# A change to a kernel

A Trainium2 kernel in raw Bass. Each change is traced through the code before it is run; then its result is given, and at the end why.

## The reference

~~~python
import numpy as np
import jax
import jax.numpy as jnp
def _softmax(x, axis=-1):
    return jax.nn.softmax(x, axis=axis)
def _gelu(x):
    return jax.nn.gelu(x, approximate=True)
def _silu(x):
    return jax.nn.silu(x)
def _sigmoid(x):
    return jax.nn.sigmoid(x)
def _layernorm(x, axis=-1, eps=1e-05):
    m = jnp.mean(x, axis=axis, keepdims=True)
    v = jnp.var(x, axis=axis, keepdims=True)
    return (x - m) / jnp.sqrt(v + eps)
def _scatter_add(tgt, idx, src, axis=0):
    return tgt.at[idx].add(src)
def _segment_sum(src, seg, n):
    return jax.ops.segment_sum(src, seg, n)
kernel_name = 'mk_adaln_d1_jaxref_r8_0cb672'
def setup_inputs(seed: int=0):
    np.random.seed(seed)
    _w = jnp.asarray
    def _L0_attn_setup():
        import jax, jax.numpy as jnp
        import numpy as np
        HEADS = 8
        BLOCK = 32
        key = jax.random.key(seed)
        ks = jax.random.split(key, 4)
        b, n, d, f = (4, 512, 128, 128)
        x = jax.random.normal(ks[0], (b, n, d), dtype=jnp.float32)
        w_qkv = jax.random.normal(ks[1], (3 * d, d), dtype=jnp.float32) * d ** (-0.5)
        w_out = jax.random.normal(ks[2], (d, d), dtype=jnp.float32) * d ** (-0.5)
        b_out = jnp.zeros((d,), dtype=jnp.float32)
        proj = jax.random.normal(ks[3], (HEADS, d // HEADS, f), dtype=jnp.float32) * (d // HEADS) ** (-0.5)
        return {'x': x, 'w_qkv': w_qkv, 'w_out': w_out, 'b_out': b_out, 'proj': proj}
    _L0_attn_in = _L0_attn_setup()
    def _L0_ffn_setup():
        import jax, jax.numpy as jnp
        import numpy as np
        E, D, F, GATE_DIM = (8, 128, 512, 16)
        B, T = (2, 256)
        key = jax.random.key(seed)
        ks = jax.random.split(key, 7)
        s = 0.02
        return {'hidden_states': jax.random.normal(ks[0], (B, T, D), dtype=jnp.float32), 'w_red': jax.random.normal(ks[1], (D, GATE_DIM), dtype=jnp.float32) * s, 'wg': jax.random.normal(ks[2], (E, GATE_DIM), dtype=jnp.float32), 'w1': jax.random.normal(ks[3], (E, D, F), dtype=jnp.float32) * s, 'b1': jax.random.normal(ks[4], (E, F), dtype=jnp.float32) * s, 'w2': jax.random.normal(ks[5], (E, F, D), dtype=jnp.float32) * s, 'b2': jax.random.normal(ks[6], (E, D), dtype=jnp.float32) * s}
    _L0_ffn_in = _L0_ffn_setup()
    _L0_c = _w((lambda *s: np.random.randn(*s).astype(np.float32) * 0.05)(4, 128))
    _L0_wmod = _w((lambda *s: np.random.randn(*s).astype(np.float32) * 0.05)(128, 6 * 128) * 128 ** (-0.5))
    _d = {'L0_attn_x': _L0_attn_in['x'], 'L0_attn_w_qkv': _L0_attn_in['w_qkv'], 'L0_attn_w_out': _L0_attn_in['w_out'], 'L0_attn_b_out': _L0_attn_in['b_out'], 'L0_attn_proj': _L0_attn_in['proj'], 'L0_ffn_w_red': _L0_ffn_in['w_red'], 'L0_ffn_wg': _L0_ffn_in['wg'], 'L0_ffn_w1': _L0_ffn_in['w1'], 'L0_ffn_b1': _L0_ffn_in['b1'], 'L0_ffn_w2': _L0_ffn_in['w2'], 'L0_ffn_b2': _L0_ffn_in['b2'], 'L0_c': _L0_c, 'L0_wmod': _L0_wmod}
    _x0 = _d['L0_attn_x']
    _d['L0_attn_x'] = jax.random.normal(jax.random.fold_in(jax.random.key(seed), 1), (4, 1024, 128), dtype=_x0.dtype)
    del _x0
    return _d
def reference(L0_attn_x, L0_attn_w_qkv, L0_attn_w_out, L0_attn_b_out, L0_attn_proj, L0_ffn_w_red, L0_ffn_wg, L0_ffn_w1, L0_ffn_b1, L0_ffn_w2, L0_ffn_b2, L0_c, L0_wmod):
    def _L0_attn_ref(x, w_qkv, w_out, b_out, proj):
        import jax, jax.numpy as jnp
        import numpy as np
        HEADS = 8
        BLOCK = 32
        b, n, d = x.shape
        h = HEADS
        hd = d // h
        nb = n // BLOCK
        qkv = x @ w_qkv.T
        q, k, v = jnp.split(qkv, 3, axis=-1)
        def to_blocks(t):
            return t.reshape(b, n, h, hd).transpose(0, 2, 1, 3).reshape(b, h, nb, BLOCK, hd)
        q, k, v = (to_blocks(q), to_blocks(k), to_blocks(v))
        qp = jax.nn.elu(jnp.einsum('bhcsd,hdf->bhcsf', q, proj)) + 1.0
        kp = jax.nn.elu(jnp.einsum('bhcsd,hdf->bhcsf', k, proj)) + 1.0
        kv = jnp.einsum('bhcsf,bhcsd->bhcfd', kp, v)
        num = jnp.einsum('bhcsf,bhcfd->bhcsd', qp, kv)
        ksum = kp.sum(axis=3)
        z = 1.0 / (jnp.einsum('bhcsf,bhcf->bhcs', qp, ksum) + 1e-08)
        out = num * z[..., None]
        out = out.reshape(b, h, n, hd).transpose(0, 2, 1, 3).reshape(b, n, d)
        return out @ w_out.T + b_out
    def _L0_ffn_ref(hidden_states, w_red, wg, w1, b1, w2, b2):
        import jax, jax.numpy as jnp
        import numpy as np
        E, D, F, GATE_DIM = (8, 128, 512, 16)
        B, T = (2, 256)
        b, t, c = hidden_states.shape
        x = hidden_states.reshape(-1, c)
        red = x @ w_red
        wg_n = wg / jnp.maximum(jnp.linalg.norm(wg, axis=1, keepdims=True), 0.0001)
        logits = red @ wg_n.T
        gates = jax.nn.softmax(logits, axis=1)
        idx = jnp.argmax(gates, axis=1)
        scores = jnp.take_along_axis(gates, idx[:, None], axis=1)
        h = jax.nn.gelu(jnp.einsum('td,edf->etf', x, w1) + b1[:, None, :], approximate=False)
        y = jnp.einsum('etf,efd->etd', h, w2) + b2[:, None, :]
        out = jnp.take_along_axis(y, idx[None, :, None], axis=0)[0]
        out = out * scores
        return out.reshape(b, t, c)
    x = L0_attn_x
    mod = (_silu(L0_c) @ L0_wmod).reshape(L0_c.shape[0], 6, 1, -1)
    sa, ca, ga, sb, cb, gb = (mod[:, 0], mod[:, 1], mod[:, 2], mod[:, 3], mod[:, 4], mod[:, 5])
    ga = (2 * (ga >= 0) - 1) * jnp.maximum(jnp.abs(ga), 0.25)
    gb = (2 * (gb >= 0) - 1) * jnp.maximum(jnp.abs(gb), 0.25)
    h = _layernorm(x, axis=-1) * (1 + ca) + sa
    x = x + ga * _L0_attn_ref(h, L0_attn_w_qkv, L0_attn_w_out, L0_attn_b_out, L0_attn_proj)
    h = _layernorm(x, axis=-1) * (1 + cb) + sb
    x = x + gb * _L0_ffn_ref(h, L0_ffn_w_red, L0_ffn_wg, L0_ffn_w1, L0_ffn_b1, L0_ffn_w2, L0_ffn_b2)
    return x
_drawn_inputs = setup_inputs
def setup_inputs(seed=0):
    import zlib
    import numpy as np
    out = dict(_drawn_inputs(seed))
    spreads = {'L0_attn_b_out': (0.0, 0.341)}
    factors = {'L0_attn_proj': 8.0,
     'L0_ffn_w_red': 8.0,
     'L0_ffn_wg': 8.0,
     'L0_ffn_w1': 8.0,
     'L0_ffn_b1': 8.0,
     'L0_ffn_w2': 8.0,
     'L0_ffn_b2': 23.641}
    for name, (base, spread) in spreads.items():
        noise = np.random.default_rng([zlib.crc32(name.encode()), seed]).standard_normal(out[name].shape)
        drawn = base * np.exp(spread * noise) if base else spread * noise
        out[name] = jnp.asarray(drawn.astype(out[name].dtype))
    for name, factor in factors.items():
        out[name] = (out[name] * factor).astype(out[name].dtype)
    return out
~~~

## The kernel

This version passes the check below. Parts that the changes do not touch are left out, as marked.

~~~python
from contextlib import ExitStack
import concourse.bass as bass
from concourse import mybir
P = 128
ALU = mybir.AluOpType
ACT = mybir.ActivationFunctionType
AX = mybir.AxisListType
F32 = mybir.dt.float32
F32R = mybir.dt.float32r
BF16 = mybir.dt.bfloat16
I32 = mybir.dt.int32
EPS = 1e-5
def adaln_kernel(nc, x, w_qkv, w_out, b_out, proj, w_red, wg, w1, b1_t, w2, b2, c_cols, wmod, out):
    B, N, D = x.shape
    H, HD, FEAT = proj.shape
    E, _, F = w1.shape
    GD = w_red.shape[1]
    T = B * N
    NT = T // P
    TG = 4
    GT = TG * P
    NG = T // GT
    GB_ = N // GT
    BLK = 32
    NC = P // BLK
    VW = HD + 1
    HH = H // 2
    FC = F // P
    REGION = T + P
# ... lines 30 to 36 stand in the diff
    LATE = SLOTS - EARLY
    EARLY_TILES = EARLY_G * TG
    WHOLE = SLOTS // RING * RING
# ... lines 40 to 45 stand in the diff
    of = out.rearrange("b n d -> (b n) d")
    sorted_rows = nc.dram_tensor("sorted_rows", [DUMMY + P, R], F32, kind="Internal").ap()
    ctx = ExitStack()
    with ctx:
        def sb(name, shape, dt=F32):
            return ctx.enter_context(nc.sbuf_tensor(name, shape, dt))
        def sem(name):
            return ctx.enter_context(nc.semaphore(name))
# ... lines 54 to 70 left out
        mod_bc = sb("mod_bc", [P, B, 4, D])
# ... lines 72 to 82 left out
        ident = sb("ident", [P, P])
        before = sb("before", [P, P], BF16)
        ones_b = sb("ones_b", [P, P], BF16)
# ... lines 86 to 92 stand in the diff
        ln2_ve = sb("ln2_ve", [P, TG])
        neg_half = sb("neg_half", [P, TG])
        ln1_rs = sb("ln1_rs", [P, TG])
# ... lines 96 to 122 left out
        pick = sb("pick", [P, TG, E], BF16)
        carry = sb("carry", [P, E])
        posf = sb("posf", [P, TG, E])
# ... lines 126 to 132 left out
        def rec_of(g):
            if isinstance(g, int):
                return rec[:, g % RECS, :].rearrange("p (t r) -> p t r", t=TG)
            return rec[:, bass.ds(g % RECS, 1), :].rearrange("p a (t r) -> p (a t) r", t=TG)
        def pos_of(g):
            return pos[:, bass.ds(g % RECS, 1), :].rearrange("p a t -> p (a t)")
# ... lines 139 to 145 stand in the diff
        full = sb("full", [P, E, NT])
        nt = sb("nt", [P, E])
# ... lines 148 to 168 left out
        rin = sb("rin", [P, RING, R])
# ... lines 170 to 176 left out
        y1 = sb("y1", [P, 2, D])
        y2 = sb("y2", [P, 2, D])
# ... lines 179 to 181 left out
        ps = ctx.enter_context(nc.psum_tensor("ps", [P, 8, 512], F32))
        x_ps = [ps[:, 2 * i:2 * i + 2, :] for i in range(2)]
        a_ps = ps[:, 4, 0:GT // NC]
# ... lines 185 to 190 stand in the diff
            return ps[:, 4 if s_early or b % 2 == 0 else 6, 0:D]
        m_ps = ps[:, 7, :]
        o_ps_last = ps[:, 7, 0:TG * NC * VW]
        l_attn = sem("l_attn"); l_mod = sem("l_mod"); l_c = sem("l_c"); l_gate = sem("l_gate"); l_x0 = sem("l_x0"); l_x = sem("l_x")
        l_exp = sem("l_exp")
        c_pool = sem("c_pool"); c_tri = sem("c_tri"); c_dve = sem("c_dve"); c_mix = sem("c_mix"); c_exp = sem("c_exp"); set_silu = sem("set_silu")
# ... lines 197 to 205 left out
        s_on = sem("s_on"); s_ot = sem("s_ot"); s_x2 = sem("s_x2"); s_ln2 = sem("s_ln2"); s_h2 = sem("s_h2")
        s_rt = sem("s_rt"); s_pick = sem("s_pick"); s_sc = sem("s_sc"); s_lgd = sem("s_lgd"); s_ps = sem("s_ps"); s_pos = sem("s_pos")
        s_hi = sem("s_hi"); s_lo = sem("s_lo"); s_vs = sem("s_vs"); s_nh = sem("s_nh"); s_lgs = sem("s_lgs"); s_ids = sem("s_ids"); s_xc = sem("s_xc"); s_nm = sem("s_nm"); s_gs = sem("s_gs"); s_pr = sem("s_pr"); f_s = sem("f_s"); seq_pool = sem("seq_pool"); seq_dve = sem("seq_dve"); s_rs1 = sem("s_rs1"); s_rs2 = sem("s_rs2"); s_tab = sem("s_tab"); s_cr = sem("s_cr"); s_table = sem("s_table"); s_ta = sem("s_ta"); s_tail = sem("s_tail")
        f_in = [sem(f"f_in{b}") for b in range(RING)]
        f_t = sem("f_t"); f_table = sem("f_table"); f_ts = sem("f_ts"); f_w = sem("f_w"); f_wa = sem("f_wa"); f_m = sem("f_m"); f_oa = sem("f_oa"); s_early = sem("s_early"); s_th = sem("s_th"); f_h = sem("f_h"); f_g = sem("f_g")
        f_y = sem("f_y"); f_yd = sem("f_yd");
        f_out = [sem(f"f_out{b}") for b in range(RING)]
# ... lines 213 to 219 stand in the diff
            sp.dma_start(proj_bd[:, 0, :], proj.rearrange("h k f -> (h k) f")).then_inc(l_attn, 16)
            xt = xf.rearrange("(t p) d -> p t d", p=P)
            sp.dma_start(x_all[:, 0:TG, :], xt[:, 0:TG, :]).then_inc(l_x0, 16)
            sp.dma_start(cT[:, :], c_cols).then_inc(l_c, 16)
            sp.dma_start(wmod_sb[:, :], wmod).then_inc(l_mod, 16)
            sp.dma_start(wo_sb[:, :], w_out).then_inc(l_gate, 16)
            sp.dma_start(bout_bc[:, :], b_out.rearrange("(a d) -> a d", a=1).partition_broadcast(P)).then_inc(l_gate, 16)
            sp.dma_start(wred_sb[:, :], w_red).then_inc(l_gate, 16)
            sp.dma_start(wg_sb[:, :], wg).then_inc(l_gate, 16)
            sp.dma_start(x_all[:, TG:NT, :], xt[:, TG:NT, :]).then_inc(l_x, 16)
            by_expert = w1b2[:, :].rearrange("p (e f) -> p e f", e=E)
            sp.dma_start(by_expert[:, :, 0:F], w1.rearrange("e d f -> d e f")).then_inc(l_exp, 16)
            sp.dma_start(w2_sb[:, :].rearrange("p (e c d) -> p e c d", e=E, c=FC),
                         w2.rearrange("e (c p) d -> p e c d", p=P)).then_inc(l_exp, 16)
# ... lines 234 to 240 stand in the diff
                return sp.value_load(row_i[0:1, s:s + 1], min_val=0, max_val=DUMMY)
            def load_slot(s, b):
                row = sp.value_load(row_i[0:1, bass.ds(s, 1)], min_val=0, max_val=DUMMY)
                sp.dma_start(rin[:, b, :], sorted_rows[bass.ds(row, P), :]).then_inc(f_in[b], 16)
            def reload_slot(s, b):
                sp.wait_ge(f_yd, s - RING + 1)
                load_slot(s, b)
            sp.wait_ge(s_early, 1)
            rows = [row_of(s) for s in range(RING)]
            for i in range(RECS):
                sp.wait_ge(s_scat[i], 16 * TG * ((EARLY_G - i + RECS - 1) // RECS))
            for s, row in enumerate(rows):
                fetch(s, row)
            for s in range(RING, RING + RING // 2):
                reload_slot(s, s % RING)
            sp.wait_ge(s_table, 1)
            for e in range(PADS_SP):
                pad_region(sp, e)
# ... lines 259 to 271 stand in the diff
            for s in range(WHOLE, SLOTS):
                reload_slot(s, s % RING)
        @block.gpsimd
        def _(pool):
            g_ = nc.gpsimd
            g_.memset(ident[:, :], 0.0).then_inc(c_pool, 1)
            g_.memset(ones_b[:, :], 1.0).then_inc(c_pool, 1)
            g_.memset(blk_mask[:, :, :], 1.0).then_inc(c_pool, 1)
            g_.memset(neg_half[:, :], -0.5)
            g_.memset(tri[:, :, :], 1.0).then_inc(c_tri, 1)
# ... lines 282 to 297 left out
            g_.affine_select(out=blk_mask[:, :, :], in_=blk_mask[:, :, :], compare_op=ALU.is_ge, fill=0.0,
                             base=0, pattern=[[-BLK, NC], [0, VW]], channel_multiplier=1).then_inc(c_pool, 1)
# ... lines 300 to 325 left out
            def setup_rows():
                pool.wait_ge(set_mod, 1)
                pool.wait_ge(set_turn, 1)
                g_.tensor_tensor(wo_g[:, :, :], woT[:, :].unsqueeze(1).broadcast_to([P, B, P]), mod_bc[:, :, 0, :],
                                 ALU.mult).then_inc(set_wog, 1)
                pool.wait_ge(set_wog, 1)
                pool.wait_ge(l_gate, 64)
                g_.tensor_tensor(mod_bc[:, :, 0, :], mod_bc[:, :, 0, :],
                                 bout_bc[:, :].unsqueeze(1).broadcast_to([P, B, D]), ALU.mult).then_inc(set_bout, 1)
# ... lines 335 to 337 left out
            def residual_base(g, first):
# ... lines 339 to 341 left out
                if not first:
                    pool.wait_ge(s_x2, g)
                g_.tensor_tensor(xb[:, :, :], x_all[:, bass.ds(g * TG, TG), :],
                                 mod_bc[:, bass.ds(g // GB_, 1), 0, :].broadcast_to([P, TG, D]), ALU.add).then_inc(s_xb, 1)
            def split_lo(g):
                pool.wait_ge(s_hi, g + 1)
                g_.tensor_tensor(hT_lo[:, bass.ds(g % 2, 1), :].rearrange("p a n -> p (a n)"), hT[:, :],
                                 hT_hi[:, bass.ds(g % 2, 1), :].rearrange("p a n -> p (a n)").bitcast(F32), ALU.subtract).then_inc(s_lo, 1)
            def norm2_scale(g, first):
                pool.wait_ge(s_rs2, g + 1)
                pool.wait_ge(s_nh, g + 1)
                g_.tensor_tensor(h2[:, :, :], h2[:, :, :], ln2_rs[:, :].unsqueeze(2).broadcast_to([P, TG, D]), ALU.mult).then_inc(s_nm, 1)
                pool.wait_ge(s_nm, g + 1)
                if not first:
                    pool.wait_ge(s_h2t, g)
                g_.tensor_tensor(h2m_of(g), h2[:, :, :], mod_bc[:, bass.ds(g // GB_, 1), 1, :].broadcast_to([P, TG, D]),
                                 ALU.add).then_inc(s_h2, 1)
# ... lines 359 to 366 stand in the diff
                    pool.wait_ge(s_pos, g + 1)
                    pool.wait_ge(s_gbs, g + 1)
                    pool.wait_ge(s_ids, g + 1)
                    pool.wait_ge(s_h2, g + 1)
                for t in tiles:
                    g_.indirect_dma_start(out=sorted_rows[:, :],
                                          out_offset=bass.IndirectOffsetOnAxis(ap=pos[:, g % RECS, t:t + 1], axis=0),
                                          in_=rec[:, g % RECS, t * R:(t + 1) * R], in_offset=None).then_inc(s_scat[g % RECS], 16)
            def step(g, nxt=False, prev=False, prev2=False, prev3=False, firstp=False, firstp2=False):
# ... lines 376 to 392 left out
                if prev3:
                    scatter(g - 3, [3])
                if isinstance(g, int) and g == 0:
# ... lines 396 to 401 stand in the diff
            split_lo(0)
            step(0, nxt=True)
            step(1, nxt=True, prev=True, firstp=True)
            step(2, nxt=True, prev=True, prev2=True, firstp2=True)
            for g in range(3, NG - 1):
                step(g, nxt=True, prev=True, prev2=True, prev3=True)
            step(NG - 1, prev=True, prev2=True, prev3=True)
            def put_early(s):
                wait_then(f_yd, s + 1)
                g_.indirect_dma_start(out=of[:, :], out_offset=bass.IndirectOffsetOnAxis(ap=tok_early[:, s:s + 1], axis=0),
                                      in_=yo_early[:, s, :], in_offset=None, bounds_check=T - 1,
                                      oob_is_err=False).then_inc(f_oa, 16)
            def put(s, b):
                wait_then(f_yd, s + 1)
                g_.indirect_dma_start(out=of[:, :], out_offset=bass.IndirectOffsetOnAxis(ap=tok[:, b:b + 1], axis=0),
# ... lines 417 to 427 stand in the diff
            scatter(NG - 1)
            for s in range(EARLY):
# ... lines 430 to 439 left out
        def _(act):
            act.wait_ge(l_c, 16)
            nc.scalar.activation(ecT[:, :], cT[:, :], ACT.Exp, scale=-1.0).then_inc(c_exp, 1)
            def keep_mix_k(i):
                act.wait_ge(p_mix, 2 * i + 2)
                nc.scalar.copy(mix_hi[:, 1, 4 * i:4 * i + 4, :].rearrange("p h f -> p (h f)"), ps[:, 2 * i + 1, :]).then_inc(set_khi, 1)
# ... lines 446 to 487 left out
            def keep_in(s, b):
                act.wait_ge(f_t, s + 1)
                nc.scalar.copy(sT[:, b % 2, :], s_bank(isinstance(s, int) and s < EARLY, b)).then_inc(f_ts, 1)
# ... lines 491 to 499 left out
            def take_early(s):
# ... lines 501 to 503 left out
                nc.scalar.copy(w_slot[s % RING], w1b2[:, bass.ds(e * (F + D), F + D)]).then_inc(f_wa, 1)
            def step(g, now, prev, prev2, nxt, first=False, first2=False):
                for h in range(H):
# ... lines 507 to 513 left out
                    if h == 4 and prev2:
                        keep_logits(g - 2)
                    if now:
                        exp_head(g, h, older)
                    else:
# ... lines 519 to 525 stand in the diff
                    if h == 5 and is_last(g):
                        act.wait_ge(s_early, 2)
                        act.wait_ge(l_exp, 64)
# ... lines 529 to 561 left out
            keep_logits(NG - 1)
            gelu(4, 0)
            take_early(6)
            gate_exp(NG - 1)
            keep_in(6, 6)
            gelu(5, 1)
            act.wait_ge(s_table, 1)
            for e in range(PADS_SP, E):
                pad_region(act, e)
            for s in range(RING + 1, EARLY):
                take_early(s)
                keep_in(s, s)
                gelu(s - 1, (s - 1) % 2)
            gelu(EARLY - 1, (EARLY - 1) % 2)
            act.wait_ge(s_table, 3)
            keep_in(EARLY, EARLY)
            with act.Fori(EARLY, WHOLE - RING + 1, RING) as s:
                for b in range(RING):
                    keep_in(s + b + 1, b + 1)
# ... lines 581 to 586 left out
        def _(pe):
            mm = nc.tensor.matmul
# ... lines 589 to 622 left out
            def setup_turns():
# ... lines 624 to 628 left out
                nc.tensor.transpose(ps[0:GD, 6, 2 * P:2 * P + E], wg_u[:, :], ident[0:E, 0:E]).then_inc(p_turn, 1)
            def setup_gate():
                pe.wait_ge(set_turn, 1)
                mm(ps[:, 6, 0:E], wredT[:, :], wgT[:, :], start=True, stop=True).then_inc(p_gate, 1)
            def feats(g, h):
# ... lines 634 to 638 left out
                for j in range(2):
# ... lines 640 to 643 left out
                    mm(x_ps[h % 2][:, j, :], mix_hi[:, j, h, :], hi, start=False, stop=True).then_inc(s_x, 1)
            def scores(g, h):
# ... lines 646 to 648 left out
                for t in range(TG):
                    for c_ in range(NC):
                        at = t * P + c_ * BLK
                        last = mm(a_ps[c_ * BLK:(c_ + 1) * BLK, t * BLK:(t + 1) * BLK],
                                  phi[:, h % 4, 1, at:at + BLK], phi[:, h % 4, 0, at:at + BLK], start=True, stop=True)
                last.then_inc(s_a, 1)
# ... lines 655 to 663 stand in the diff
                    for q in range(HH):
                        last = mm(to[q * BLK:(q + 1) * BLK, t * NC * VW:(t + 1) * NC * VW], a_sb[:, half, q, t, :],
                                  vbd[:, t, half * HH + q, :, :].rearrange("p c d -> p (c d)"), start=True, stop=True)
                last.then_inc(s_av, 1)
            def project_out(g, bank=m_ps):
# ... lines 669 to 686 left out
            def gate(g, bank=m_ps):
                pe.wait_ge(s_h2ts, g + 1)
                for t in range(TG):
                    last = mm(bank[:, t * E:(t + 1) * E], h2T[:, t, :], w_gate[:, :], start=True, stop=True)
# ... lines 691 to 702 stand in the diff
                nc.tensor.transpose(s_bank(isinstance(s, int) and s < EARLY, b), rin[:, b, 0:D], ident[:, :]).then_inc(f_t, 1)
            def hidden_half(s, b, j):
                for i in range(2):
                    c_ = 2 * j + i
                    last = mm(h_ps[b % 2][:, j, i * P:(i + 1) * P], w_slot[b][:, c_ * P:(c_ + 1) * P], sT[:, b % 2, :],
# ... lines 708 to 737 left out
            def step(g, prev, prev2, nxt):
                for h in range(H):
                    feats(g, h)
                    if h == 0:
# ... lines 742 to 753 stand in the diff
                    if h >= 2:
                        scores(g, h - 2)
                    if isinstance(g, int) and g == 0:
# ... lines 757 to 762 left out
                    if h == 0 and prev:
                        if isinstance(g, int) and g == 1:
# ... lines 765 to 772 stand in the diff
                        apply_values(g - 1, 1, False)
                    if h == 5 and nxt:
# ... lines 775 to 800 left out
            pe.wait_ge(s_x2, NG)
# ... lines 802 to 811 left out
            pe.wait_ge(s_pos, NG - 1)
# ... lines 813 to 825 left out
            pe.wait_ge(s_table, 3)
            pe.wait_ge(s_pos, NG)
# ... lines 828 to 838 left out
            outer(SLOTS - 2, (SLOTS - 2) % RING, expert_of(SLOTS - 2))
            outer(SLOTS - 1, (SLOTS - 1) % RING, expert_of(SLOTS - 1))
# ... lines 841 to 848 stand in the diff
                else:
                    dve.wait_ge(l_x, 16)
                for t in tiles:
                    last = v.bn_stats(ln1_st[:, t, :], x_all[:, bass.ds(g * TG + t, 1), :].rearrange("p a d -> p (a d)"))
# ... lines 853 to 860 left out
            def norm1_variance(g):
                dve.wait_ge(s_ln1, 3 * g + 2)
                v.tensor_scalar(ln1_ve[:, :], ln1_mv[:, :, 1], EPS, None, ALU.add).then_inc(s_ln1, 1)
            def split_hi(g, first):
# ... lines 865 to 867 left out
                v.tensor_copy(hT_hi[:, bass.ds(g % 2, 1), :].rearrange("p a n -> p (a n)"), hT[:, :]).then_inc(s_hi, 1)
# ... lines 869 to 872 left out
            v.tensor_scalar(ecT[:, :], ecT[:, :], 1.0, None, ALU.add).then_inc(c_dve, 1)
            dve.wait_ge(c_dve, 2)
            v.reciprocal(ecT[:, :], ecT[:, :]).then_inc(c_dve, 1)
            dve.wait_ge(c_dve, 3)
# ... lines 877 to 881 left out
            def split_mix(j, i, part):
                at = slice(4 * i, 4 * i + 4)
# ... lines 884 to 923 left out
            rows = mod_bc[:, :, 0:4:3, :]
# ... lines 925 to 1021 left out
            def route_below(g):
                dve.wait_ge(s_rt, 3 * g + 1)
                v.tensor_tensor(lgd[:, :, :], lg_sb[:, :, :], top[:, :].unsqueeze(2).broadcast_to([P, TG, E]), ALU.subtract).then_inc(s_lgd, 1)
            def route_first(g):
                dve.wait_ge(s_lgd, g + 1)
                v.scalar_tensor_tensor(out=cand[:, :, :], in0=lgd[:, :, :], scalar=0.0,
                                       in1=rev[:, :].unsqueeze(1).broadcast_to([P, TG, E]), op0=ALU.is_ge, op1=ALU.mult).then_inc(s_rt, 1)
# ... lines 1029 to 1033 left out
            def score_sum(g):
                dve.wait_ge(s_ex, g + 1)
                if isinstance(g, int) and g >= NG - 2:
                    v.tensor_scalar(lden[:, :, :], lge[:, :, :], -1.0, 1.0, ALU.mult, ALU.add).then_inc(s_th, 1)
                    dve.wait_ge(s_th, 3 * (g - NG + 2) + 1)
                    v.reciprocal(lden[:, :, :], lden[:, :, :]).then_inc(s_th, 1)
                    dve.wait_ge(s_th, 3 * (g - NG + 2) + 2)
                    v.scalar_tensor_tensor(out=lden[:, :, :], in0=lge[:, :, :], scalar=1.0, in1=lden[:, :, :],
                                           op0=ALU.add, op1=ALU.mult).then_inc(s_th, 1)
                    dve.wait_ge(s_th, 3 * (g - NG + 2) + 3)
                    v.tensor_reduce(lgs[:, :], lden[:, :, :], AX.X, ALU.add).then_inc(s_gs, 1)
                else:
                    v.tensor_reduce(lgs[:, :], lge[:, :, :], AX.X, ALU.add).then_inc(s_gs, 1)
            def score_inverse(g, first):
                dve.wait_ge(s_gs, g + 1)
                if not first:
                    dve.wait_ge(s_gbs, g)
                v.reciprocal(score[:, :], lgs[:, :]).then_inc(s_sc, 1)
# ... lines 1052 to 1062 stand in the diff
                v.tensor_reduce(posr[:, :], posr3[:, :, :], AX.X, ALU.add).then_inc(s_pr, 1)
            def position_out(g, first):
                dve.wait_ge(s_pr, g + 1)
                v.tensor_copy(pos_of(g), posr[:, :]).then_inc(s_pos, 1)
            def early_counts():
                dve.wait_ge(s_cr, EARLY_G + 1)
                v.tensor_tensor(cnt[:, :], carry[:, :], region0[:, :], ALU.subtract).then_inc(s_ta, 1)
                dve.wait_ge(s_ta, 1)
                v.tensor_tensor(full[:, :, 0:EARLY_TILES], cnt[:, :].unsqueeze(2).broadcast_to([P, E, EARLY_TILES]),
                                tiles128[:, 1:EARLY_TILES + 1].unsqueeze(1).broadcast_to([P, E, EARLY_TILES]), ALU.is_ge).then_inc(s_ta, 1)
                dve.wait_ge(s_ta, 2)
                v.tensor_reduce(nt[:, :], full[:, :, 0:EARLY_TILES], AX.X, ALU.add).then_inc(s_ta, 1)
                dve.wait_ge(s_ta, 3)
                v.tensor_tensor(upto[:, :, :], tri[:, :, :], nt[:, :].unsqueeze(1).broadcast_to([P, E, E]), ALU.mult)
                v.tensor_scalar(skip[:, :], nt[:, :], -float(P), float(REGION), ALU.mult, ALU.add).then_inc(s_ta, 1)
            def early_past():
                dve.wait_ge(s_ta, 4)
                v.tensor_reduce(enda[:, 1:E + 1], upto[:, :, :], AX.X, ALU.add).then_inc(s_ta, 1)
                dve.wait_ge(s_ta, 5)
                v.tensor_tensor(past[:, 0:EARLY, :], slot_no[:, 0:EARLY].unsqueeze(2).broadcast_to([P, EARLY, E]),
                                enda[:, 1:E + 1].unsqueeze(1).broadcast_to([P, EARLY, E]), ALU.is_ge).then_inc(s_ta, 1)
                dve.wait_ge(s_ta, 6)
                v.tensor_tensor(hop[:, 0:EARLY, :], past[:, 0:EARLY, :], skip[:, :].unsqueeze(1).broadcast_to([P, EARLY, E]), ALU.mult)
                v.tensor_reduce(expf[:, 0:EARLY], past[:, 0:EARLY, :], AX.X, ALU.add).then_inc(s_ta, 1)
                dve.wait_ge(s_ta, 7)
                v.tensor_reduce(rowf[:, 0, 0:EARLY], hop[:, 0:EARLY, :], AX.X, ALU.add).then_inc(s_ta, 1)
            def early_table():
                dve.wait_ge(s_ta, 8)
                v.scalar_tensor_tensor(out=row_i[:, 0:EARLY], in0=slot_no[:, 0:EARLY], scalar=float(P), in1=rowf[:, 0, 0:EARLY],
                                       op0=ALU.mult, op1=ALU.add).then_inc(s_early, 1)
                v.tensor_copy(exp_i[:, 0:EARLY], expf[:, 0:EARLY]).then_inc(s_early, 1)
            def early_rest():
                v.tensor_scalar(enda[:, 1:E + 1], enda[:, 1:E + 1], float(EARLY), None, ALU.min).then_inc(s_ta, 1)
                dve.wait_ge(s_ta, 9)
                v.tensor_tensor(done[:, 0:E], enda[:, 1:E + 1], enda[:, 0:E], ALU.subtract).then_inc(s_ta, 1)
                dve.wait_ge(s_ta, 10)
                v.tensor_tensor(hop_a[:, :], done[:, 1:E + 1], done[:, 0:E], ALU.subtract).then_inc(s_ta, 1)
                v.tensor_scalar(row_base[:, :], slot_no[:, 0:LATE], done[:, 0:1], float(P), ALU.add, ALU.mult)
# ... lines 1101 to 1112 stand in the diff
                normalise_out(NG - 1, 1)
                turn_o(NG - 1, False)
                norm2_center(NG - 2, range(TG), False)
            def step(g, prev, prev2, nxt, first=False, firstp=False, firstp2=False):
                for h in range(H):
# ... lines 1118 to 1158 left out
                    if h == 4:
# ... lines 1160 to 1162 left out
                        if prev2:
                            route_below(g - 2)
                        keep_values(g, 3, first)
                        if prev2:
                            route_first(g - 2)
                    if h == 5 and prev:
# ... lines 1169 to 1180 stand in the diff
                    if is_last(g):
                        if h == 1:
                            early_counts()
                        if h == 2:
                            early_past()
                        if h == 3:
# ... lines 1187 to 1192 stand in the diff
                        if prev2:
                            position_rows(g - 2)
                        if prev:
                            norm2_center(g - 1, range(0, 1), firstp)
                        if prev2:
                            position_own(g - 2)
# ... lines 1199 to 1212 left out
            def take_weights(s, b):
                e = dve.value_load(exp_i[0:1, bass.ds(s, 1)], min_val=0, max_val=E - 1)
                v.tensor_copy(w_slot[b], w1b2[:, bass.ds(e * (F + D), F + D)]).then_inc(f_w, 1)
            def add_bias(s, b):
                early = isinstance(s, int) and s < EARLY
                if early:
                    dve.wait_ge(f_wa, s + 1)
                else:
                    dve.wait_ge(f_w, s + 1 - EARLY)
                dve.wait_ge(f_y, s + 1)
                v.tensor_tensor(y1[:, b % 2, :], y_bank(early, b), w_slot[b][:, F:F + D], ALU.add).then_inc(f_s, 1)
            def scale_add(s, b, k):
                early = isinstance(s, int) and s < EARLY
# ... lines 1226 to 1236 stand in the diff
            residual(NG - 1)
            norm2_stats(NG - 1)
            add_bias(0, 0)
# ... lines 1240 to 1249 left out
            score_inverse(NG - 2, False)
            position_rows(NG - 2)
            position_own(NG - 2)
            position_sum(NG - 2)
            position_out(NG - 2, False)
            add_bias(2, 2)
# ... lines 1256 to 1261 stand in the diff
            position_rows(NG - 1)
            position_own(NG - 1)
# ... lines 1264 to 1270 stand in the diff
                            tiles128[:, :].unsqueeze(1).broadcast_to([P, E, NT]), ALU.is_gt).then_inc(s_tab, 1)
            dve.wait_ge(s_tab, 2)
            v.tensor_reduce(nt[:, :], full[:, :, :], AX.X, ALU.add).then_inc(s_tab, 1)
# ... lines 1274 to 1278 left out
            v.scalar_tensor_tensor(out=skip[:, :], in0=rest[:, :], scalar=-float(P), in1=hop_a[:, :],
                                   op0=ALU.mult, op1=ALU.add).then_inc(s_tab, 1)
            dve.wait_ge(s_tab, 5)
            v.tensor_reduce(endt[:, :], upto[:, :, :], AX.X, ALU.add).then_inc(s_tab, 1)
            dve.wait_ge(s_tab, 6)
            v.tensor_tensor(past[:, :, :], slot_no[:, 0:LATE].unsqueeze(2).broadcast_to([P, LATE, E]),
                            endt[:, :].unsqueeze(1).broadcast_to([P, LATE, E]), ALU.is_ge).then_inc(s_tab, 1)
            dve.wait_ge(s_tab, 7)
            v.tensor_tensor(hop[:, :, :], past[:, :, :], skip[:, :].unsqueeze(1).broadcast_to([P, LATE, E]), ALU.mult).then_inc(s_tab, 1)
            dve.wait_ge(s_tab, 8)
            v.tensor_reduce(rowf[:, 0, :], hop[:, :, :], AX.X, ALU.add).then_inc(s_tab, 1)
            dve.wait_ge(s_tab, 9)
            v.tensor_tensor(rowf[:, 1, :], rowf[:, 0, :], row_base[:, :], ALU.add).then_inc(s_tab, 1)
            dve.wait_ge(s_tab, 10)
            v.tensor_scalar(row_i[:, EARLY:SLOTS], rowf[:, 1, :], float(DUMMY), None, ALU.min).then_inc(s_table, 1)
            v.tensor_reduce(expf[:, :], past[:, :, :], AX.X, ALU.add).then_inc(s_tab, 1)
            dve.wait_ge(s_tab, 11)
            v.tensor_scalar(exp_i[:, EARLY:SLOTS], expf[:, :], float(E - 1), None, ALU.min).then_inc(s_table, 1)
# ... lines 1297 to 1337 left out
~~~

## The check

Each version is built for the chip and then run in the instruction-level simulator with its race detector on. The run must end, and the outputs must be finite and agree with the reference within bounds. A version can fail by a data race, a semaphore race, a deadlock, NaN or inf, wrong values, a read of memory that it has not written, or a refusal by the build. The simulator fills memory that was never written with NaN and refuses most reads of bytes that still belong to an earlier tile. The race detector takes semaphore waits and drains, with what follows from them, as order. Queue order serves between TensorE's matmuls and transposes, except in the row-tile case below; on another engine it does not order a compute instruction's write after an earlier compute instruction's read, whatever the distance. It also counts as data races, when nothing orders them, two engines on one PSUM bank and 32-partition quadrant, reads included; two matmuls from different row tiles of one tiling mode into one bank and quadrant; and two Pool instructions in which different Q7 cores both read or both write the same 16 partitions, the cores being counted from each operand's start partition. A wait on an engine's compute instruction covers its earlier compute instructions. Most reads of SBUF or PSUM bytes last written under another tensor's name are refused, padding included.

## Change 1, to the kernel above

~~~diff
--- before.py
+++ after.py
@@ -30,7 +30,7 @@
     DUMMY = E * REGION
     SLOTS = NT + E - 1
     RECS = 3
-    PADS_SP = E - 3
+    PADS_SP = E - 2
     RING = 6
     EARLY_G = NG - 3
     EARLY = (EARLY_G * GT - E * (P - 1)) // P // RING * RING
@@ -40,6 +40,10 @@
     HEAD = EARLY + RING - 1
     BODY = HEAD + (SLOTS - 1 - HEAD) // RING * RING
     R = 3 * D + 1
+    ID = slice(D, D + 1)
+    X2 = slice(D + 1, 2 * D + 1)
+    GB = slice(2 * D + 1, R)
+    PR = D + 1
     assert D == P and FEAT == P and H * HD == P and HH == NC and 2 * HD == BLK
     assert EARLY == 2 * RING and EARLY * P + E * (P - 1) <= EARLY_G * GT
     xf = x.rearrange("b n d -> (b n) d")
@@ -86,7 +90,7 @@
         blk_mask = sb("blk_mask", [P, NC, VW])
         rev = sb("rev", [P, E])
         ids = sb("ids", [P, NT])
-        pad_rec = sb("pad_rec", [P, R])
+        pad_rec = sb("pad_rec", [P, PR])
         ln1_st = sb("ln1_st", [P, TG, 6])
         ln1_mv = sb("ln1_mv", [P, TG, 2])
         ln1_ve = sb("ln1_ve", [P, TG])
@@ -139,7 +143,7 @@
         def is_last(g):
             return isinstance(g, int) and g == NG - 1
         def x2_of(g):
-            return rec_of(g)[:, :, D:2 * D]
+            return rec_of(g)[:, :, X2]
         def h2m_of(g):
             return rec_of(g)[:, :, 0:D]
         cnt = sb("cnt", [P, E])
@@ -185,6 +189,8 @@
         t_ps = ps[:, 5, :]
         o_ps = ps[:, 6, 0:TG * NC * VW]
         h_ps = [ps[:, 2 * i:2 * i + 2, :] for i in range(2)]
+        def rank_of(g):
+            return m_ps if isinstance(g, int) and g >= NG - 2 else ps[:, 6, TG * NC * VW:512]
         def s_bank(s_early, b):
             return ps[:, 5 if s_early or b % 2 == 0 else 7, 0:P]
         def y_bank(s_early, b):
@@ -213,7 +219,7 @@
         block = ctx.enter_context(nc.Block())
         def pad_region(eng, e):
             row = eng.value_load(carry_i[0:1, e:e + 1], min_val=e * REGION, max_val=e * REGION + T)
-            eng.dma_start(sorted_rows[bass.ds(row, P), :], pad_rec[:, :]).then_inc(s_tail, 16)
+            eng.dma_start(sorted_rows[bass.ds(row, P), 0:PR], pad_rec[:, :]).then_inc(s_tail, 16)
         @block.sync
         def _(sp):
             sp.dma_start(wqkv_sb[:, :, :], w_qkv.rearrange("(j r) d -> r j d", j=3)).then_inc(l_attn, 16)
@@ -234,7 +240,7 @@
             sp.dma_start(b1_cols[:, :], b1_t).then_inc(l_exp, 16)
             sp.dma_start(by_expert[:, :, F:F + D], b2.rearrange("(a e) f -> a e f", a=1).partition_broadcast(P)).then_inc(l_exp, 16)
             sp.wait_ge(c_dve, 1)
-            sp.dma_start(sorted_rows[DUMMY:DUMMY + P, :], pad_rec[:, :]).then_inc(s_tail, 16)
+            sp.dma_start(sorted_rows[DUMMY:DUMMY + P, 0:PR], pad_rec[:, :]).then_inc(s_tail, 16)
             def fetch(s, row):
                 sp.dma_start(rin[:, s % RING, :], sorted_rows[bass.ds(row, P), :]).then_inc(f_in[s % RING], 16)
             def row_of(s):
@@ -259,13 +265,15 @@
             for s in range(RING + RING // 2, EARLY):
                 reload_slot(s, s % RING)
             sp.wait_ge(s_table, 2)
-            rows = [row_of(s) for s in range(EARLY, EARLY + RING)]
+            row = row_of(EARLY)
             sp.wait_ge(s_tail, 16 * (E + 1))
             for i in range(RECS):
                 sp.wait_ge(s_scat[i], 16 * TG * ((NG - i + RECS - 1) // RECS))
-            for s, row in zip(range(EARLY, EARLY + RING), rows):
+            for s in range(EARLY, EARLY + RING):
                 sp.wait_ge(f_yd, s - RING + 1)
                 fetch(s, row)
+                if s + 1 < EARLY + RING:
+                    row = row_of(s + 1)
             with sp.Fori(EARLY + RING, WHOLE - RING + 1, RING) as s:
                 for b in range(RING):
                     reload_slot(s + b, b)
@@ -359,8 +367,8 @@
             def build_scale(g, first):
                 pool.wait_ge(s_sc, g + 1)
                 to = rec_of(g)
-                g_.tensor_copy(to[:, :, 3 * D:3 * D + 1], ids[:, bass.ds(g * TG, TG)].unsqueeze(2)).then_inc(s_ids, 1)
-                g_.tensor_tensor(to[:, :, 2 * D:3 * D], mod_bc[:, bass.ds(g // GB_, 1), 3, :].broadcast_to([P, TG, D]),
+                g_.tensor_copy(to[:, :, ID], ids[:, bass.ds(g * TG, TG)].unsqueeze(2)).then_inc(s_ids, 1)
+                g_.tensor_tensor(to[:, :, GB], mod_bc[:, bass.ds(g // GB_, 1), 3, :].broadcast_to([P, TG, D]),
                                  score[:, :].unsqueeze(2).broadcast_to([P, TG, D]), ALU.mult).then_inc(s_gbs, 1)
             def scatter(g, tiles=range(TG)):
                 if 0 in tiles:
@@ -396,6 +404,8 @@
                     setup_rows()
                 if prev2:
                     build_scale(g - 2, firstp2)
+                if is_last(g):
+                    scatter(g - 2, [0])
                 if prev:
                     pool.wait_ge(s_ln2, 3 * g)
                     rsqrt(ln2_rs[:, :], ln2_ve[:, :], s_rs2)
@@ -417,11 +427,12 @@
                                       in_=yo[:, b, :], in_offset=None, bounds_check=T - 1,
                                       oob_is_err=False).then_inc(f_out[b], 16)
             residual_base(NG - 1, False)
-            scatter(NG - 3, [0, 1])
+            scatter(NG - 3, [1])
             norm2_scale(NG - 2, False)
+            scatter(NG - 3, [2])
             pool.wait_ge(s_ln2, 3 * NG)
             rsqrt(ln2_rs[:, :], ln2_ve[:, :], s_rs2)
-            scatter(NG - 3, [2, 3])
+            scatter(NG - 3, [3])
             build_scale(NG - 2, False)
             scatter(NG - 2)
             build_scale(NG - 1, False)
@@ -519,7 +530,7 @@
                         older()
                     if h == 0 and now:
                         keep_v(g, first)
-                    if h == 5 and prev2:
+                    if h == (4 if is_last(g) else 5) and prev2:
                         gate_exp(g - 2)
                     if h == 5 and nxt:
                         keep_hT(g + 1, False)
@@ -655,9 +666,9 @@
             def apply_values(g, half, first):
                 pe.wait_ge(s_asb, H * g + HH * (half + 1))
                 pe.wait_ge(s_vbd, g + 1)
-                if is_last(g) and half == 1:
-                    pe.wait_ge(s_cr, NG - 1)
-                elif not first:
+                if half == 0 and g >= 2:
+                    pe.wait_ge(s_cr, g if g < NG - 1 else NG - 1)
+                if not first and not (is_last(g) and half == 1):
                     pe.wait_ge(s_on, 2 * g + half)
                 to = o_ps_last if is_last(g) and half == 1 else o_ps
                 for t in range(TG):
@@ -691,12 +702,13 @@
                 last.then_inc(s_lg, 1)
             def rank(g):
                 pe.wait_ge(s_pick, g + 1)
+                at = rank_of(g)
                 for t in range(TG):
                     for u in range(t + 1):
-                        mm(m_ps[:, t * E:(t + 1) * E], before[:, :] if u == t else ones_b[:, :], pick[:, u, :],
+                        mm(at[:, t * E:(t + 1) * E], before[:, :] if u == t else ones_b[:, :], pick[:, u, :],
                            start=(u == 0), stop=(u == t))
                 for t in range(TG):
-                    last = mm(m_ps[:, TG * E:(TG + 1) * E], ones_b[:, :], pick[:, t, :], start=(t == 0), stop=(t == TG - 1))
+                    last = mm(at[:, TG * E:(TG + 1) * E], ones_b[:, :], pick[:, t, :], start=(t == 0), stop=(t == TG - 1))
                 last.then_inc(s_rk, 1)
             def turn_in(s, b, k):
                 pe.wait_ge(f_in[b], 16 * (k + 1))
@@ -742,12 +754,13 @@
                         values(g)
                     if h == 3 and prev2:
                         gate(g - 2)
+                    if h == 5 and is_last(g):
+                        rank(g - 2)
                     if h == 5 and prev:
                         if prev2:
                             pe.wait_ge(s_lgs, g - 1)
                         project_out(g - 1)
-                    if h == 7 and prev2:
-                        pe.wait_ge(s_x2, g)
+                    if h == 6 and prev2 and not is_last(g):
                         rank(g - 2)
                     if h < 2 and prev:
                         scores(g - 1, h + 6)
@@ -765,8 +778,6 @@
                             pe.wait_ge(set_gate, 1)
                         apply_values(g - 1, 0, isinstance(g, int) and g == 1)
                     if h == 2 and prev2:
-                        if not (isinstance(g, int) and g == 2):
-                            pe.wait_ge(s_pos, g - 2)
                         pe.wait_ge(s_x2, g - 1)
                         turn_h2(g - 2)
                     if h == 2 and prev:
@@ -841,8 +852,8 @@
         @block.vector
         def _(dve):
             v = nc.vector
-            v.memset(pad_rec[:, 0:3 * D], 0.0)
-            v.memset(pad_rec[:, 3 * D:R], float(T)).then_inc(c_dve, 1)
+            v.memset(pad_rec[:, 0:D], 0.0)
+            v.memset(pad_rec[:, ID], float(T)).then_inc(c_dve, 1)
             def norm1_stats(g, tiles, first):
                 if first:
                     dve.wait_ge(l_x0, 16)
@@ -1052,11 +1063,11 @@
             def position_rows(g):
                 dve.wait_ge(s_rk, g + 1)
                 dve.wait_ge(s_cr, g + 1)
-                v.tensor_tensor(posf[:, :, :], m_ps[:, 0:TG * E].rearrange("p (t e) -> p t e", e=E),
+                v.tensor_tensor(posf[:, :, :], rank_of(g)[:, 0:TG * E].rearrange("p (t e) -> p t e", e=E),
                                 carry[:, :].unsqueeze(1).broadcast_to([P, TG, E]), ALU.add).then_inc(s_ps, 1)
             def position_own(g):
                 dve.wait_ge(s_ps, 2 * g + 1)
-                v.tensor_tensor(carry[:, :], m_ps[:, TG * E:(TG + 1) * E], carry[:, :], ALU.add).then_inc(s_cr, 1)
+                v.tensor_tensor(carry[:, :], rank_of(g)[:, TG * E:(TG + 1) * E], carry[:, :], ALU.add).then_inc(s_cr, 1)
                 v.tensor_tensor(posr3[:, :, :], posf[:, :, :], pick[:, :, :], ALU.mult).then_inc(s_ps, 1)
             def position_sum(g):
                 dve.wait_ge(s_ps, 2 * g + 2)
@@ -1101,12 +1112,8 @@
                 dve.wait_ge(s_ta, 11)
                 v.tensor_scalar(hop_a[:, :], hop_a[:, :], float(P), float(REGION), ALU.mult, ALU.add).then_inc(s_ta, 1)
             def last_head():
-                position_rows(NG - 3)
-                position_own(NG - 3)
                 normalise_sum(NG - 1, 0)
-                position_sum(NG - 3)
                 normalise_inverse(NG - 1, 0)
-                position_out(NG - 3, False)
                 normalise_out(NG - 1, 0)
                 normalise_sum(NG - 1, 1)
                 normalise_inverse(NG - 1, 1)
@@ -1169,12 +1176,15 @@
                         residual(g - 1)
                     if h == 5 and nxt:
                         split_hi(g + 1, False)
+                    if h == 5 and is_last(g):
+                        score_sum(g - 2)
+                        score_inverse(g - 2, firstp2)
                     if h == 6:
-                        if prev2:
+                        if prev2 and not is_last(g):
                             score_sum(g - 2)
                         if prev:
                             norm2_stats(g - 1)
-                        if prev2:
+                        if prev2 and not is_last(g):
                             score_inverse(g - 2, firstp2)
                         if prev:
                             norm2_moments(g - 1)
@@ -1187,6 +1197,11 @@
                             early_table()
                         if h == 5:
                             early_rest()
+                        if h == 6:
+                            position_rows(NG - 3)
+                            position_own(NG - 3)
+                            position_sum(NG - 3)
+                            position_out(NG - 3, False)
                         if h == 7:
                             last_head()
                     if h == 7 and not is_last(g):
@@ -1226,11 +1241,11 @@
                 if not (isinstance(s, int) and s < EARLY + RING):
                     dve.wait_ge(f_out[b], 16 * k)
                 to, at = (yo_early[:, s, :], tok_early[:, s:s + 1]) if early else (yo[:, b, :], tok[:, b:b + 1])
-                v.tensor_copy(at, rin[:, b, 3 * D:R])
+                v.tensor_copy(at, rin[:, b, ID])
                 dve.wait_ge(f_s, s + 1)
-                v.tensor_tensor(y2[:, b % 2, :], y1[:, b % 2, :], rin[:, b, 2 * D:3 * D], ALU.mult).then_inc(f_m, 1)
+                v.tensor_tensor(y2[:, b % 2, :], y1[:, b % 2, :], rin[:, b, GB], ALU.mult).then_inc(f_m, 1)
                 dve.wait_ge(f_m, s + 1)
-                v.tensor_tensor(to, y2[:, b % 2, :], rin[:, b, D:2 * D], ALU.add).then_inc(f_yd, 1)
+                v.tensor_tensor(to, y2[:, b % 2, :], rin[:, b, X2], ALU.add).then_inc(f_yd, 1)
             def finish(s, b, k=0):
                 add_bias(s, b)
                 scale_add(s, b, k)
@@ -1256,6 +1271,7 @@
             route_max(NG - 1)
             route_below(NG - 1)
             route_first(NG - 1)
+            add_bias(3, 3)
             scale_add(2, 2, 0)
             score_sum(NG - 1)
             score_inverse(NG - 1, False)
@@ -1264,7 +1280,6 @@
             position_sum(NG - 1)
             v.tensor_copy(carry_i[:, :], carry[:, :]).then_inc(s_table, 1)
             position_out(NG - 1, False)
-            add_bias(3, 3)
             v.tensor_tensor(cnt[:, :], carry[:, :], region0[:, :], ALU.subtract).then_inc(s_tab, 1)
             dve.wait_ge(s_tab, 1)
             v.tensor_tensor(full[:, :, :], cnt[:, :].unsqueeze(2).broadcast_to([P, E, NT]),
~~~

### Trace

1. Constants: B=4, N=1024, T=4096, NT=32, NG=8, REGION=4224, DUMMY=33792, SLOTS=39, EARLY_G=5, EARLY=(2560−1016)//128//6·6=12, LATE=27, R=385, PR=129. The hunks in order:
- `PADS_SP` 5→6: SP pads six regions, ACT two; `s_tail` still totals 16·9.
- New slices: ID=128, X2=129:257, GB=257:385.
- `pad_rec` shrinks from [P,385] to [P,129].
- `x2_of` moves to X2.
- `rank_of`: `m_ps` (bank 7) for g≥6, else bank 6 columns 272:512 (TG·NC·VW=4·4·17=272).
- `pad_region` and the DUMMY pad write only columns 0:129 of `sorted_rows`.
- SP: `row_of` loads are interleaved with the late fetches.
- `build_scale` writes ID and GB.
- Pool: `scatter(5,[0])` moves into step 7; the tail scatters tiles 1, 2, 3 singly.
- ACT: `gate_exp(5)` at h=4 in step 7.
- PE: `apply_values` waits on `s_cr`; `rank` targets `rank_of`, at h=6 (h=5 in step 7); waits on `s_x2` and `s_pos` are removed.
- DVE: memsets resized; `position_*` read `rank_of`; positions of group 5 move to h=6 of step 7; `score_*(5)` to h=5; `scale_add` uses new slices; `add_bias(3, 3)` moves earlier.

2. Record layout. H2 0:128, ID 128, X2 129:257, GB 257:385 tile the 385 columns without overlap. Writers `h2m_of`, `build_scale`, `x2_of` and the readers in `scale_add` and `turn_in` use matching slices. All are fp32 at element offsets, so alignment is legal. Real records are scattered whole, `rec[:, g % RECS, t * R:(t + 1) * R]`.

3. Who writes columns 129:385 of a padding row? `sorted_rows` is an Internal DRAM tensor. Its printed writers are `scatter`, `pad_region` and the DUMMY pad. The two pads now write `[..., 0:PR]` only. `scatter` writes only rows named by `pos`, one per token, inside the expert regions. Columns X2 and GB of every padding row therefore have no writer. The fetch is unchanged: `sp.dma_start(rin[:, s % RING, :], sorted_rows[bass.ds(row, P), :])`, all 385 columns.

4. Are such rows fetched? Early slots 0..11 use `nt` from `ALU.is_ge` against `tiles128[:, 1:...]`, which counts full tiles only, so they hold real records. The late table uses `ALU.is_gt`, which counts partial tiles as well. Expert e has ceil(cnt_e/128) tiles. The counts sum to 4096. Either some count is not a multiple of 128, and that expert's last tile reads padding rows past `carry`; or all are multiples, the total is 32 tiles, and slots 32..38 are clamped by `ALU.min` to DUMMY, whose 128 rows are all padding. In both cases a late slot among 12..38 brings unwritten columns 129:385 into `rin`. No routing avoids it.

5. What do those bytes become? The simulator fills never-written memory with NaN. `turn_in` reads `rin[:, b, 0:D]`, zero for padding, so the expert matmuls stay finite. Then `scale_add` runs `v.tensor_tensor(y2[...], y1[...], rin[:, b, GB], ALU.mult)` over all 128 partitions: NaN on the padding partitions. `v.tensor_tensor(to, y2, rin[:, b, X2], ALU.add)` puts NaN into `yo[:, b, :]`. `put` scatters with `tok` = float(T)=4096, `bounds_check=T - 1`, `oob_is_err=False`, so those rows miss `of`. The output stays clean, yet `rin`, `y2` and `yo` carry NaN on the way. The bytes were not written under another tensor's name, so the refusal for foreign bytes does not apply; the stated handling of unwritten memory is the NaN fill.

6. Bank 6 shared by `rank` and `o_ps` (columns 0:272). Can `rank(g-2)` at h=6 of step g meet the DVE reads of `o_ps`? `apply_values(g-1, 1)` stands at h=2. `rank` waits `pe.wait_ge(s_pick, g + 1)` for its own group. The pick follows `route_first(g - 2)` at DVE h=4, and a wait on a DVE instruction covers earlier ones. Where `normalise_out(g-1, 1)` stands is left out. PE also runs `project_out(g - 1)` at h=5 before `rank`; its body is left out.

7. Can the next `apply_values` overwrite bank 6 while DVE reads the ranks? `s_cr` reads g+1 before `position_own(g)` and g+2 after it. Step 2: `rank(0)` at h=6, `position_own(0)` lifts `s_cr` to 2. Step 3 calls `apply_values(2, 0)`, which waits `s_cr` ≥ 2: closed. Step 5: `apply_values(4, 0)` waits 4, reached by `position_own(2)` in step 4. Step 7: `apply_values(6, 0)` waits 6, from `position_own(4)`; `apply_values(7, 0)` waits 7, from `position_own(5)` at DVE h=6. The increment sits on the last PSUM read of the pair, so it covers `position_rows` too. `rank(g+1)` comes later on PE than that wait.

8. `start=True` in bank 6. The Trainium skill, "PSUM — Partial Sum Buffer", states that a first matmul clears the written-bits of the whole bank, not the data. In `rank` each column group finishes before the next starts, and every `apply_values` matmul has `start=True, stop=True`. No open group is cut.

9. Removed waits. `pe.wait_ge(s_x2, g)` guarded `m_ps` against `rank`; ranks 0..5 no longer use bank 7. `pe.wait_ge(s_pos, g - 2)` guarded bank 7 against `turn_h2` while positions read it; those reads are now in bank 6. `apply_values(7, 1)` into `o_ps_last` lost its own `s_cr` wait, but `apply_values(7, 0)` precedes it with `s_cr` ≥ 7. Whether DVE's `residual(6)` read of bank 7 is covered: it stands at h=5, before `position_own(5)` at h=6, so the same wait covers it.

10. Step 7 reorder, a cycle? PE `gate(5)` at h=3 feeds ACT `keep_logits(5)` and `gate_exp(5)` at h=4; `gate_exp` needs `route_below(5)` at DVE h=4. PE `rank(5)` at h=5 needs the pick, DVE `residual(6)` at h=5 needs `project_out(6)` after `rank(5)`. The pick's place is left out; if it stands after `residual` in DVE order a cycle would form. Pool `scatter(5,[0])` waits `s_pos` ≥ 6 from DVE h=6, where `norm2_stats` and `norm2_moments` precede it; the Pool `rsqrt` comes after the scatter and DVE consumes it at h=7 or later. No cycle appears in the printed lines.

11. `carry` is written by `position_own(5)` at h=6, after `early_counts` read it at h=1; the DVE waits on `s_ta` cover that read. Tail scatter: tiles 0,1,2,3 of group 5 each go once, so `s_scat` totals hold. SP's `row_of` calls all follow `s_table` ≥ 2.

12. `add_bias(3, 3)` now precedes `scale_add(2, 2, 0)`. It writes `y1[:, 1]`, last read by `scale_add(1, ...)`, whose `f_m` wait closes that read; its place is left out. `f_s` ≥ 3 is met by `add_bias(2)` first, DVE being in order. It needs `f_y` ≥ 4, and PE's tail is left out, so a stall there cannot be tested.

13. Weighing. The possible faults are a bank 6 conflict (step 6) and a stall (steps 10, 12), each resting on unseen lines and none shown by printed ones. The fault of steps 3 to 5 is certain on every schedule and every routing: late fetches read unwritten columns 129:385, and `scale_add` computes on them. The values are dropped before the output, which leaves some room for a pass, and the fetch itself may be reported as an unwritten read. With the NaN fill as the stated behaviour, the forecast is NaN met on the way in the first late slot with padding.

Verdict before the run: it produces NaN or inf (chance of passing: 17 in 100).

### Result

The version produced NaN or inf.

~~~text
NonfiniteError: sorted_rows has 30720 nan elements, 62.33766233766234%
~~~

## Trying a fix

Steps 3 and 4 found this fault. The percentage gives 49280 elements, one fetched block of 128 by 385; 30720 is 120 padding rows times the 256 columns 129:385. `PR = D + 1` leaves those columns unwritten. Padding must supply finite values across the width that `fetch` and `load_slot` read.

~~~diff
--- before.py
+++ after.py
@@ -44,5 +44,5 @@
     X2 = slice(D + 1, 2 * D + 1)
     GB = slice(2 * D + 1, R)
-    PR = D + 1
+    PR = R
     assert D == P and FEAT == P and H * HD == P and HH == NC and 2 * HD == BLK
     assert EARLY == 2 * RING and EARLY * P + E * (P - 1) <= EARLY_G * GT
@@ -854,4 +854,5 @@
             v = nc.vector
             v.memset(pad_rec[:, 0:D], 0.0)
+            v.memset(pad_rec[:, D + 1:PR], 0.0)
             v.memset(pad_rec[:, ID], float(T)).then_inc(c_dve, 1)
             def norm1_stats(g, tiles, first):
~~~

`pad_region` and the DUMMY pad again write all 385 columns, from a `pad_rec` whose three parts are all set before `c_dve` reaches 1, its count unchanged. `pad_rec` returns to its passing size, so space should hold. The remaining risk is what the message hid: the left-out place of `normalise_out(6, 1)` against `rank(5)` in bank 6, and the moved `add_bias(3, 3)`. The printed waits make a pass likely. Chance of passing: 85 in 100.

The patched version passed the check.

The run confirms that full-width padding clears the message and that the rest of the change passes with it; the patched version was not run on a chip. The patch cures the fault and adds no wait. It gives up the narrow padding: `pad_rec` is again [P, 385], 1024 bytes more per partition, and all nine padding DMAs are full width. The new record order, `PADS_SP`, `rank_of` and the reorders stay. No hunk was tested alone.

## Why change 1 failed

The rule comes from the message and the check: NaN in the DRAM region that a DMA reads stops the run, even if it never reaches an output. Before the change, two memsets over all of `pad_rec` and full-width pad DMAs protected the fetch.

By the printed code, only the checker objects. `turn_in` reads the zeroed columns `0:D`, `scale_add` is elementwise per partition, and padding rows carry id 4096, which `bounds_check=T - 1` with `oob_is_err=False` is written to drop.

The trace in hindsight. Steps 3 and 4 decided it. Two clauses off the fault are wrong by the printed code. Step 10 has DVE consume the Pool `rsqrt`, but the printed reader of `ln2_rs` is Pool's own `norm2_scale`. Step 11 says all of SP's `row_of` calls follow `s_table` ≥ 2, but the first `RING` of them follow only `sp.wait_ge(s_early, 1)`; the late ones do follow it. Step 5 placed the NaN in `rin`, `y2` and `yo`; the message names `sorted_rows`, so the stop likely came at the fetch, which step 13 allowed for. Steps 6, 10 and 12, and the `turn_h2` and `residual` parts of step 9, rested on left-out lines. The trace named no second fault, only doubts. The patched version leaves `rank_of`, the step 7 reorder and the earlier `add_bias(3, 3)` as the change made them, and it passes, so the check found neither a bank 6 conflict nor a stall there.

To carry over. When a change narrows the DMA that fills padding or dummy rows of an Internal DRAM tensor, compare its column range with every DMA that later reads those rows. Columns fetched but never written stop this check even when the rows are dropped before the output.
